# A change to a kernel

A Trainium2 kernel in raw Bass. Each change is traced through the code before it is run; then its result is given, and at the end why.

## The inputs

From the reference program:

~~~python
kernel_name = 'mk_seq_postln_d1_jaxref_r4_756a73'
_drawn_inputs = setup_inputs
def setup_inputs(seed: int=0):
    np.random.seed(seed)
    _w = jnp.asarray
    def _L0_attn_setup():
        import jax, jax.numpy as jnp
        from jax import lax
        import numpy as np
        DIM = 256
        HEADS = 16
        B, N = (2, 512)
        def sn_dense(x, W, u, sigma_param):
            v = lax.stop_gradient(W @ u)
            v = lax.stop_gradient(v / jnp.linalg.norm(v, ord=2))
            u2 = lax.stop_gradient(W.T @ v)
            u2 = lax.stop_gradient(u2 / jnp.linalg.norm(u2, ord=2))
            sigma = jnp.einsum('c,cd,d->', v, W, u2)
            return x @ (sigma_param[0] / sigma * W)
        key = jax.random.key(seed)
        ks = jax.random.split(key, 5)
        std = 0.1
        batch = jax.random.normal(ks[0], (B, N, DIM), dtype=jnp.float32)
        W_qkv = jax.random.normal(ks[1], (DIM, 3 * DIM), dtype=jnp.float32) * std
        W_proj = jax.random.normal(ks[2], (DIM, DIM), dtype=jnp.float32) * std
        u_qkv = jax.random.normal(ks[3], (3 * DIM,), dtype=jnp.float32)
        u_qkv = u_qkv / jnp.linalg.norm(u_qkv)
        u_proj = jax.random.normal(ks[4], (DIM,), dtype=jnp.float32)
        u_proj = u_proj / jnp.linalg.norm(u_proj)
        sigma_qkv = jnp.ones((1,), dtype=jnp.float32)
        sigma_proj = jnp.ones((1,), dtype=jnp.float32)
        return {'batch': batch, 'W_qkv': W_qkv, 'u_qkv': u_qkv, 'sigma_qkv': sigma_qkv, 'W_proj': W_proj, 'u_proj': u_proj, 'sigma_proj': sigma_proj}
    _L0_attn_in = _L0_attn_setup()
    def _L0_ffn_setup():
        import jax, jax.numpy as jnp
        import numpy as np
        FP8_MAX = 448.0
        key = jax.random.key(seed)
        k_x, k_w, k_b = jax.random.split(key, 3)
        B, S, IN, OUT = (4, 2048, 256, 256)
        x = jax.random.normal(k_x, (B, S, IN), dtype=jnp.float32)
        w_fp32 = jax.random.normal(k_w, (OUT, IN), dtype=jnp.float32)
        weight_fp8 = w_fp32.astype(jnp.float8_e4m3fn).astype(jnp.float32)
        bias = jax.random.normal(k_b, (OUT,), dtype=jnp.float32)
        input_scale = jnp.ones((1,), dtype=jnp.float32)
        weight_scale = jnp.ones((1,), dtype=jnp.float32)
        return {'x': x, 'weight_fp8': weight_fp8, 'bias': bias, 'input_scale': input_scale, 'weight_scale': weight_scale}
    _L0_ffn_in = _L0_ffn_setup()
    _d = {'L0_attn_batch': _L0_attn_in['batch'], 'L0_attn_W_qkv': _L0_attn_in['W_qkv'], 'L0_attn_u_qkv': _L0_attn_in['u_qkv'], 'L0_attn_sigma_qkv': _L0_attn_in['sigma_qkv'], 'L0_attn_W_proj': _L0_attn_in['W_proj'], 'L0_attn_u_proj': _L0_attn_in['u_proj'], 'L0_attn_sigma_proj': _L0_attn_in['sigma_proj'], 'L0_ffn_weight_fp8': _L0_ffn_in['weight_fp8'], 'L0_ffn_bias': _L0_ffn_in['bias'], 'L0_ffn_input_scale': _L0_ffn_in['input_scale'], 'L0_ffn_weight_scale': _L0_ffn_in['weight_scale']}
    _x0 = _d['L0_attn_batch']
    _d['L0_attn_batch'] = jax.random.normal(jax.random.fold_in(jax.random.key(seed), 1), (16, 1024, 256), dtype=_x0.dtype)
    del _x0
    return _d
def setup_inputs(seed=0):
    import zlib
    import numpy as np
    out = dict(_drawn_inputs(seed))
    spreads = {}
    factors = {}
    for name, (base, spread) in spreads.items():
        noise = np.random.default_rng([zlib.crc32(name.encode()), seed]).standard_normal(out[name].shape)
        drawn = base * np.exp(spread * noise) if base else spread * noise
        out[name] = jnp.asarray(drawn.astype(out[name].dtype))
    for name, factor in factors.items():
        out[name] = (out[name] * factor).astype(out[name].dtype)
    return out
~~~

## The kernel

This version passes the check below. Parts that the changes do not touch are left out, as marked.

~~~python
import concourse.bass as bass
from concourse import mybir
from contextlib import ExitStack
FP32 = mybir.dt.float32
BF16 = mybir.dt.bfloat16
U32 = mybir.dt.uint32
ALU = mybir.AluOpType
ACT = mybir.ActivationFunctionType
AX = mybir.AxisListType
P = 128
NB, N, D = 16, 1024, 256
H, HD = 16, 16
HG = 4
NG = H // HG
GD = HG * HD
HALF = 512
NT = N // P
HT = HALF // P
KC = D // P
SCALE = float(HD) ** -0.5
# ... lines 21 to 27 left out
ROWS = len(Q_PARTS) * HD
STACK = ROWS + 3
class Memory:
    def __init__(self, nc, ctx):
        self.nc, self.ctx = nc, ctx
    def sb(self, name, shape, dt=FP32):
        return self.ctx.enter_context(self.nc.sbuf_tensor(name, shape, dt))
    def ps(self, name, shape, dt=FP32):
        return self.ctx.enter_context(self.nc.psum_tensor(name, shape, dt))
    def sem(self, name):
        return self.ctx.enter_context(self.nc.semaphore(name))
def wait_apart(eng, passed, sem, value):
    eng.wait_ge(sem, value)
    eng.sem_inc(passed, 1)
def wait_past(eng, sem, value):
    if not isinstance(value, int) or value > 0:
        eng.wait_ge(sem, value)
def weights_block(nc, mem, W, A):
    with ExitStack() as ctx:
# ... lines 47 to 68 left out
        t_qkv = m.ps("t_qkv", [P, 2, HALF])
        t_proj = m.ps("t_proj", [P, HALF])
        n_ps = m.ps("n_ps", [P, HALF])
        ffn_ps = m.ps("ffn_ps", [P, KC, D])
        loaded = m.sem("w_loaded")
# ... lines 74 to 84 left out
        with nc.Block() as block:
            @block.sync
            def _(sp):
                for c in range(KC):
                    rows = slice(c * P, (c + 1) * P)
                    sp.dma_start(qkv_raw[:, c, :], A["W_qkv"][rows, :]).then_inc(loaded, 16)
                    sp.dma_start(proj_raw[:, c, :], A["W_proj"][rows, :]).then_inc(loaded, 16)
                    sp.dma_start(ffn_raw[:, c, :], A["weight"][rows, :]).then_inc(loaded, 16)
                sp.dma_start(u_qkv[:], A["u_qkv"].partition_broadcast(P)).then_inc(loaded, 16)
                sp.dma_start(u_proj[:], A["u_proj"].partition_broadcast(P)).then_inc(loaded, 16)
                for i, name in enumerate(("sigma_qkv", "sigma_proj", "input_scale", "weight_scale")):
                    sp.dma_start(scal[:, i:i + 1], A[name].partition_broadcast(P)).then_inc(loaded, 16)
                sp.dma_start(bias_row[:], A["bias"].partition_broadcast(1)).then_inc(loaded, 16)
                sp.wait_ge(parts_ready, 1)
                sp.wait_ge(consts, 4)
                for i in range(3):
                    sp.dma_start(W["bias3"][i:i + 1, :], bias_parts[0:1, i, :]).then_inc(bias_placed, 16)
                sp.wait_ge(bias_placed, 48)
            @block.gpsimd
            def _(pool):
                pool.memset(W["ident"][:], 0.0).then_inc(const_step, 1)
# ... lines 106 to 109 left out
                for mat in (W["ident"], W["ident_b"]):
# ... lines 111 to 123 left out
            def _(pe):
                pe.wait_ge(consts, 1)
                pe.wait_ge(loaded, 16 * loads)
                for o in range(KC):
                    for c in range(KC):
                        last = nc.tensor.transpose(ffn_ps[:, c, o * P:(o + 1) * P],
                                                   ffn_raw[:, o, c * P:(c + 1) * P], W["ident"][:])
# ... lines 131 to 145 left out
            def _(dve):
# ... lines 147 to 152 left out
                dve.wait_ge(loaded, 16 * loads)
                for i, (raw, u, n) in enumerate(((qkv_raw, u_qkv, 3 * D), (proj_raw, u_proj, D))):
                    for c in range(KC):
                        step(nc.vector.tensor_tensor_reduce(
                            out=product[:, 0:n], in0=raw[:, c, :], in1=u[:], scale=1.0, scalar=0.0,
                            op0=ALU.mult, op1=ALU.add, accum_out=wu[:, i, c:c + 1]))
                for i in range(2):
                    for c in range(KC):
                        nc.vector.tensor_copy(wu_wide[:, i, c, :], wu[:, i, c:c + 1].to_broadcast([P, P]))
                nc.vector.tensor_tensor(wu_sq[:], wu[:], wu[:], ALU.mult).then_inc(wu_ready, 1)
                dve.wait_ge(ffn_t_ready, 1)
                step(nc.vector.tensor_scalar(ffn_t[:], ffn_ps[:], scal[:, 3:4], scal[:, 2:3], ALU.mult, ALU.mult))
# ... lines 165 to 173 left out
                nc.vector.reciprocal(W["inv_input_scale"][:], scal[:, 2:3])
# ... lines 175 to 179 left out
                step(nc.vector.tensor_tensor_reduce(
                    out=product[:, 0:3 * D], in0=wtwu[:, 0:3 * D], in1=wtwu[:, 0:3 * D], scale=1.0, scalar=0.0,
                    op0=ALU.mult, op1=ALU.add, accum_out=norms[:, 0:1]))
                step(nc.vector.tensor_tensor_reduce(
                    out=product[:, 0:D], in0=wtwu[:, 3 * D:4 * D], in1=wtwu[:, 3 * D:4 * D], scale=1.0, scalar=0.0,
                    op0=ALU.mult, op1=ALU.add, accum_out=norms[:, 1:2]))
                step(nc.vector.reciprocal(ratio[:], norms[:, 0:2]))
                nc.vector.tensor_tensor(ratio[:], ratio[:], norms[:, 2:4], ALU.mult).then_inc(ratio_ready, 1)
                dve.wait_ge(root_ready, 1)
                step(nc.vector.tensor_tensor(coef[:], coef[:], scal[:, 0:2], ALU.mult))
                for c in range(KC):
                    for part in range(2):
                        nc.vector.tensor_scalar(
                            W["qk"][:, c, :, part * GD:(part + 1) * GD],
                            qkv_raw[:, c, part * D:(part + 1) * D].rearrange("p (g d) -> p g d", g=NG),
                            coef[:, 0:1], None, ALU.mult)
                    nc.vector.tensor_scalar(W["v"][:, c, :], qkv_raw[:, c, 2 * D:3 * D], coef[:, 0:1], None, ALU.mult)
                    nc.vector.tensor_scalar(W["proj"][:, c, :], proj_raw[:, c, :], coef[:, 1:2], None, ALU.mult)
def project_block(nc, W, A, S, nb):
    with ExitStack() as ctx:
        m = Memory(nc, ctx)
        x_in = [m.sb(f"p_x{h}", [P, HT, D]) for h in range(2)]
        x_t = [m.sb(f"p_xt{h}", [P, KC, HALF]) for h in range(2)]
        parts = [m.sb(f"p_parts{h}", [P, 3, NG, HALF], BF16) for h in range(2)]
        left = [m.sb(f"p_left{i}", [P, HALF]) for i in range(2)]
        v_out = [m.sb(f"p_v{h}", [P, NG, HT, GD]) for h in range(2)]
        xt_ps = [m.ps(f"p_xtp{c}", [P, HALF]) for c in range(KC)]
        qk_ps = [m.ps(f"p_qkp{i}", [P, HALF]) for i in range(2)]
        v_ps = [m.ps(f"p_vp{i}", [P, HT // 2, D]) for i in range(2)]
# ... lines 209 to 221 left out
        with nc.Block() as block:
            @block.sync
            def _(sp):
                def load(b, h):
                    rows = A["x"][bass.ds(b * N + h * HALF, HALF), :]
                    sp.dma_start(x_in[h][:], rows.rearrange("(t p) d -> p t d", p=P)).then_inc(x_loaded[h], 16)
                def store(n, b, h):
                    cols = slice(h * HALF, (h + 1) * HALF)
                    sp.wait_ge(lo_ready, NG * (n + 1))
                    for part in range(3):
                        sp.dma_start(S["qk"][bass.ds(b, 1), :, part, :, cols].rearrange("a g r n -> r (a g) n"),
                                     parts[h][:, part]).then_inc(stored[h], 16)
                    sp.wait_ge(v_copied, 2 * n + 2)
                    sp.dma_start(
                        S["v"][bass.ds(b, 1), :, :, h * HT * GD:(h + 1) * HT * GD].rearrange("a g p n -> p (a g) n"),
                        v_out[h][:].rearrange("p g t d -> p g (t d)")).then_inc(stored[h], 16)
                for h in range(2):
                    sp.sem_inc(stored[h], 16)
                    load(0, h)
                with sp.Fori(0, nb - 1) as b:
                    for h in range(2):
                        sp.wait_ge(xt_ready, KC * (2 * b + h + 1))
                        load(b + 1, h)
                        store(2 * b + h, b, h)
                for h in range(2):
                    store(2 * nb - 2 + h, nb - 1, h)
                for h in range(2):
                    sp.wait_ge(stored[h], stores * nb + 16)
            @block.tensor
            def _(pe):
                def transpose_x(n, b, h):
                    pe.wait_ge(x_loaded[h], 16 * (b + 1))
                    for c in range(KC):
                        wait_past(pe, (xt_by_act, xt_by_dve)[c], n)
                        for t in range(HT):
                            last = nc.tensor.transpose(xt_ps[c][:, t * P:(t + 1) * P],
                                                       x_in[h][:, t, c * P:(c + 1) * P], W["ident"][:])
# ... lines 259 to 280 left out
                with pe.Fori(1, nb - 1) as b:
                    for h in range(2):
                        half(2 * b + h, b, h)
                half(2 * nb - 2, nb - 1, 0)
                half(2 * nb - 1, nb - 1, 1, last_half=True)
            def over_halves(eng, half):
                for h in range(2):
                    half(h, 0, h)
                with eng.Fori(1, nb) as b:
# ... lines 290 to 292 left out
            def _(act):
                def copy_xt(n, h):
                    act.wait_ge(xt_ready, KC * n + 1)
                    wait_past(act, v_copied, 2 * (n - 1))
                    nc.scalar.activation(x_t[h][:, 0, :], xt_ps[0][:], ACT.Copy).then_inc(xt_by_act, 1)
                def half(n, b, h):
                    copy_xt(n, h)
                    wait_past(act, stored[h], stores * b + 16)
                    for g in range(NG):
                        act.wait_ge(qk_ready, NG * n + g + 1)
                        nc.scalar.activation(parts[h][:, 0, g, :], qk_ps[g % 2][:], ACT.Copy).then_inc(hi_ready, 1)
                        act.wait_ge(left_ready, NG * n + g + 1)
                        nc.scalar.activation(parts[h][:, 1, g, :], left[g % 2][:], ACT.Copy).then_inc(mid_ready, 1)
                over_halves(act, half)
            @block.vector
            def _(dve):
                def half(n, b, h):
                    dve.wait_ge(xt_ready, KC * n + 2)
                    nc.vector.tensor_copy(x_t[h][:, 1, :], xt_ps[1][:]).then_inc(xt_by_dve, 1)
                    if not isinstance(n, int) or n > 0:
# ... lines 313 to 326 left out
                copy_v(2 * nb - 1, nb - 1, 1)
# ... lines 328 to 335 left out
                over_halves(pool, half)
STEPS = [(c, kt) for c in range(2) for kt in range(HT * (c + 1))]
NS = len(STEPS)
FIRST = {c: STEPS.index((c, 0)) for c in range(2)}
# ... lines 340 to 345 stand in the diff
    c, kt = STEPS[s]
    return kt >= HT * c
N_DIAG = sum(diagonal(s) for s in range(NS))
def diag_index(s):
    return sum(diagonal(i) for i in range(s))
def step_columns(s):
    c, kt = STEPS[s]
    first = max(c * HALF, kt * P)
    return first, (c + 1) * HALF - first
def maxima_jobs():
    out = []
    for qt in range(NT):
        keys = (qt + 1) * P
# ... lines 359 to 380 stand in the diff
            out.append(("split", e[1], 0, e[3]))
        if e[0] == "max" and e[2] == len(MAXIMA) - 1:
# ... lines 383 to 389 stand in the diff
    jobs_spent = steps_spent = 0
    out = [("begin", u, 0)]
    def lay_jobs():
        nonlocal jobs_spent
# ... lines 394 to 401 stand in the diff
                out.append((kind, u + du, x))
    for s in range(NS):
        if s == SPREAD_AT:
            out.append(("spread", u, 0))
        for pair in range(2):
            out.append(("scores", u, s, pair))
            steps_spent += step_columns(s)[1]
            lay_jobs()
        if s >= LAG or not first:
            behind = (s - LAG) % NS
# ... lines 412 to 417 stand in the diff
    return out
def attend_block(nc, W, S, nb):
    loops = nb - 1
    with ExitStack() as ctx:
        m = Memory(nc, ctx)
        q_stack = [m.sb(f"a_q{i}", [P, HG, N], BF16) for i in range(NG)]
        k_stack = [m.sb(f"a_k{i}", [P, HG, N], BF16) for i in range(NG)]
        v_in = [m.sb(f"a_vin{i}", [P, NT, GD]) for i in range(2)]
        v_ones = [m.sb(f"a_v{i}", [P, NT, HG, 2 * HD]) for i in range(2)]
        probs = [m.sb(f"a_probs{i}", [P, HG, HALF]) for i in range(PROBS)]
        neg_max = m.sb("a_neg_max", [P, NT, HG])
        neg_part = m.sb("a_neg_part", [P, 2, HT, HG])
        neg_left = m.sb("a_neg_left", [P, 2, HT, HG])
# ... lines 431 to 438 stand in the diff
        stack_loaded = [m.sem(f"a_stack_loaded{i}") for i in range(NG)]
        v_loaded = [m.sem(f"a_v_loaded{i}") for i in range(2)]
        scores_ready = m.sem("a_scores_ready")
        exp_done = m.sem("a_exp_done")
        causal_done = m.sem("a_causal_done")
        values_done = m.sem("a_values_done")
        evacuated = m.sem("a_evacuated")
        ring_full = m.sem("a_ring_full")
        ring_free = m.sem("a_ring_free")
        maxima_ready = m.sem("a_maxima_ready")
# ... lines 449 to 455 stand in the diff
        v_ones_ready = m.sem("a_v_ones_ready")
        stack_load = 16 * (len(Q_PARTS) + len(K_PARTS))
        shift_load = 16 * HG
        prologue = [("begin", -1, 0), ("spread", -1, 0)]
        prologue += [("max", 0, i) for i in range(MAXIMA_HALF + 3)] + [("shift", 0, 0)]
        prologue += [("max", 0, i) for i in range(MAXIMA_HALF + 3, len(MAXIMA))]
        prologue += group_events(0, first=True)
# ... lines 463 to 469 stand in the diff
        assert at_next - at_loop == NG * JOBS and NG * JOBS % RING == 0
        def run(eng, handle):
            for e in prologue:
                handle(e, 0)
            with eng.Fori(0, loops) as it:
                for e in body:
                    handle(e, it)
            for e in epilogue:
                handle(e, loops)
        with nc.Block() as block:
            @block.sync
            def _(sp):
                def load_group(u, it):
                    b, g, buf = it + u // NG, u % NG, u % NG
                    for r in range(len(Q_PARTS)):
                        rows = slice(r * HD, (r + 1) * HD)
                        for stack, part, first in ((k_stack, K_PARTS[r], GD), (q_stack, Q_PARTS[r], 0)):
                            src = S["qk"][bass.ds(b, 1), g, part, first:first + GD, :]
                            sp.dma_start(stack[buf][rows, :, :], src.rearrange("a (h d) n -> (a d) h n", h=HG)
                                         ).then_inc(stack_loaded[buf], 16)
                    if u >= 2 or not isinstance(it, int) or it > 0:
                        sp.wait_ge(v_spread, NG * it + u - 1)
                    src = S["v"][bass.ds(b, 1), g].rearrange("a p n -> (a p) n")
                    sp.dma_start(v_in[u % 2][:].rearrange("p t d -> p (t d)"), src).then_inc(v_loaded[u % 2], 16)
                def handle(e, it):
                    kind, u, x = e[:3]
                    if kind == "begin":
# ... lines 497 to 500 left out
                        elif not (isinstance(it, int) and it == loops and ahead >= NG):
                            if isinstance(it, int) and it == 0 and u < 1:
                                load_group(ahead, it)
                            else:
                                sp.wait_ge(scores_ready, 2 * NS * (NG * it + u - 1) + 1)
                                load_group(ahead, it)
                    if kind == "shift":
                        sp.wait_ge(ring_free, NG * JOBS * it + e[3] + 1)
# ... lines 509 to 522 stand in the diff
                    kind, u, x = e[:3]
                    group = NG * it + u
                    buf = u % NG
                    start_of_all = isinstance(it, int) and it == 0 and u == 0
                    if kind == "scores":
                        s, pair = x, e[3]
                        first, cols = step_columns(s)
                        c, kt = STEPS[s]
                        if isinstance(it, int) and it == 0 and s == 0 and pair == 0:
                            pe.wait_ge(k_ones_ready, NG)
                            pe.wait_ge(v_ones_ready, 1)
                        if kt == 0 and pair == 0:
                            pe.wait_ge(shift_loaded[c], shift_load * (group + 1))
                        if not (start_of_all and s == 0):
                            pe.wait_ge(exp_done, 2 * NS * group + 2 * s + pair - 1)
                        for i in range(2):
                            h = 2 * pair + i
                            last = nc.tensor.matmul(s_ps[pair][:, i, 0:cols],
                                                    k_stack[buf][0:STACK, h, kt * P:(kt + 1) * P],
                                                    q_stack[buf][0:STACK, h, first:first + cols],
                                                    start=True, stop=True)
                        last.then_inc(scores_ready, 1)
                    if kind == "values":
                        s = x
                        c, kt = STEPS[s]
                        first, cols = step_columns(s)
                        if s == 0:
                            pe.wait_ge(v_spread, group + 1)
                        if kt == 0 and not (start_of_all and c == 0):
                            pe.wait_ge(evacuated, 2 * group + c)
                        pe.wait_ge(exp_done, 2 * NS * group + 2 * s + 2)
                        if diagonal(s):
                            pe.wait_ge(causal_done, N_DIAG * group + diag_index(s) + 1)
                        at = first - c * HALF
                        for h in range(HG):
                            last = nc.tensor.matmul(pv_ps[32 * h:32 * h + 32, at:at + cols],
# ... lines 559 to 565 stand in the diff
                            pe.wait_ge(ring_free, number - RING + 1)
                    if kind == "max":
                        if x == 0:
                            pe.wait_ge(stack_loaded[buf], stack_load * (it + u // NG + 1))
                        qt, h0, heads, k0, n = MAXIMA[x]
                        for h in range(heads):
                            masked = k0 + n == (qt + 1) * P
                            last = nc.tensor.matmul(bank[:, h * n:(h + 1) * n],
                                                    q_stack[buf][0:ROWS, h0 + h, qt * P:(qt + 1) * P],
                                                    k_stack[buf][0:ROWS, h0 + h, k0:k0 + n],
                                                    start=True, stop=not masked)
                            if masked:
                                last = nc.tensor.matmul(bank[:, (h + 1) * n - P:(h + 1) * n], W["ident_b"][:],
                                                        W["causal"][:], start=False, stop=True)
                        last.then_inc(ring_full, 1)
                    if kind == "shift":
                        pe.wait_ge(split_step, 4 * (2 * group + x + 1))
                        for t in range(HT):
                            last = nc.tensor.transpose(bank[:].bitcast(BF16)[0:3 * HG, t * P:(t + 1) * P],
# ... lines 585 to 596 stand in the diff
                def handle(e, it):
                    kind, u, x = e[:3]
                    group = NG * it + u
                    start_of_all = isinstance(it, int) and it == 0 and u == 0
                    if kind == "scores":
                        s, pair = x, e[3]
                        _, cols = step_columns(s)
                        act.wait_ge(scores_ready, 2 * NS * group + 2 * s + pair + 1)
                        if pair == 0 and not (start_of_all and s < PROBS):
                            act.wait_ge(values_done, NS * group + s - PROBS + 1)
                        nc.scalar.activation(probs[s % PROBS][:, 2 * pair:2 * pair + 2, 0:cols],
                                             s_ps[pair][:, :, 0:cols], ACT.Exp, scale=SCALE).then_inc(exp_done, 1)
                    if kind == "evacuate":
# ... lines 610 to 616 stand in the diff
                                         W["ones_b"][ROWS:STACK, 0:1].unsqueeze(2).to_broadcast([3, HG, N]),
                                         ACT.Copy).then_inc(k_ones_ready, 1)
                run(act, handle)
            @block.vector
            def _(dve):
                def handle(e, it):
# ... lines 623 to 629 stand in the diff
                    if kind == "max":
                        qt, h0, heads, k0, n = MAXIMA[x]
                        if qt == 0 and not start_of_all:
                            dve.wait_ge(split_step, 4 * (2 * group - 1))
                        heads_of = slice(h0, h0 + heads)
                        to = neg_max[:, qt, heads_of] if qt < HT else neg_part[:, k0 // HALF, qt - HT, heads_of]
                        nc.vector.tensor_reduce(to, bank[:, 0:heads * n].rearrange("p (h k) -> p h k", h=heads),
                                                AX.X, ALU.max, negate=True).then_inc(ring_free, 1)
                        if x == len(MAXIMA) - 1:
                            if not start_of_all:
                                dve.wait_ge(split_step, 4 * 2 * group)
                            dve.wait_ge(ring_free, number + 1)
                            nc.vector.tensor_tensor(neg_max[:, HT:NT, :], neg_part[:, 0], neg_part[:, 1],
                                                    ALU.min).then_inc(maxima_ready, 1)
                    if kind == "shift":
                        if not start_of_all:
# ... lines 646 to 661 stand in the diff
            @block.gpsimd
            def _(pool):
                def handle(e, it):
                    kind, u, x = e[:3]
                    group = NG * it + u
                    start_of_all = isinstance(it, int) and it == 0 and u == 0
                    if kind == "spread" and not (isinstance(it, int) and it == loops and u == NG - 1):
                        if not (isinstance(it, int) and it == 0 and u < 1):
                            pool.wait_ge(values_done, NS * group)
                        wait_apart(pool, passed, v_loaded[(u + 1) % 2], 16 * (NG // 2 * it + (u + 1) // 2 + 1))
                        nc.gpsimd.tensor_copy(v_ones[(u + 1) % 2][:, :, :, 0:HD],
                                              v_in[(u + 1) % 2][:].rearrange("p t (h d) -> p t h d", h=HG)
                                              ).then_inc(v_spread, 1)
                    if kind == "scores" and e[3] == 1 and diagonal(x):
                        wait_apart(pool, passed, exp_done, 2 * NS * group + 2 * x + 2)
                        block_ = probs[x % PROBS][:, :, 0:P]
                        nc.gpsimd.affine_select(out=block_, in_=block_, compare_op=ALU.is_ge, fill=0.0, base=0,
                                                pattern=[[0, HG], [1, P]], channel_multiplier=-1
                                                ).then_inc(causal_done, 1)
                    if kind == "split":
                        steps = 4 * (2 * group + x)
                        if not start_of_all:
                            pool.wait_ge(shift_loaded[x], shift_load * group)
                        if x == 0:
                            wait_apart(pool, passed, ring_free, NG * JOBS * it + e[3] + 1)
                        else:
                            wait_apart(pool, passed, maxima_ready, group + 1)
                        tiles = slice(x * HT, (x + 1) * HT)
                        part = [shift[:, tiles, :, i] for i in range(3)]
                        nc.gpsimd.tensor_copy(part[0], neg_max[:, tiles]).then_inc(split_step, 1)
                        pool.wait_ge(split_step, steps + 1)
                        nc.gpsimd.tensor_tensor(neg_left[:, x], neg_max[:, tiles], part[0],
                                                ALU.subtract).then_inc(split_step, 1)
                        wait_apart(pool, passed, split_step, steps + 2)
# ... lines 696 to 710 stand in the diff
        x1 = [m.sb(f"f_x1{h}", [P, HT, D]) for h in two]
        scaled = [m.sb(f"f_scaled{h}", [P, HT, D]) for h in two]
        clipped = [m.sb(f"f_clipped{h}", [P, HT, D]) for h in two]
        power = m.sb("f_power", [P, HT, D])
        magic = [m.sb(f"f_magic{h}", [P, HT, D]) for h in two]
        shifted = m.sb("f_shifted", [P, HT, D])
        x_q = [m.sb(f"f_xq{h}", [P, HT, D], BF16) for h in two]
        x_qt = [m.sb(f"f_xqt{h}", [P, KC, HALF], BF16) for h in two]
        y2 = [m.sb(f"f_y2{h}", [P, HT, D]) for h in two]
        result = [m.sb(f"f_result{h}", [P, HT, D]) for h in two]
        stats = [m.sb(f"f_stats{i}", [P, HT, 6]) for i in two]
        mean_var = [m.sb(f"f_mv{i}", [P, HT, 2]) for i in two]
        var_eps = [m.sb(f"f_ve{i}", [P, HT]) for i in two]
# ... lines 724 to 737 stand in the diff
        mv_ready = [m.sem(f"f_mv_ready{i}") for i in two]
        eps_added = [m.sem(f"f_eps_added{i}") for i in two]
        rstd_ready = [m.sem(f"f_rstd_ready{i}") for i in two]
        x1_ready = m.sem("f_x1_ready")
        scaled_ready = m.sem("f_scaled_ready")
# ... lines 743 to 751 left out
        offset_ready = [m.sem(f"f_offset_ready{i}") for i in two]
        result_ready = m.sem("f_result_ready")
        stored = [m.sem(f"f_stored{h}") for h in two]
        def run(eng, parts):
            most = 3
            def turn(b, h):
                for ahead, function in parts:
                    n = 2 * b + h + ahead
                    if not isinstance(n, int) or 0 <= n < 2 * nb:
                        function(n, b + (h + ahead) // 2, (h + ahead) % 2)
            for i in range(-most, 2):
                turn(i // 2, i % 2)
            with eng.Fori(1, nb - 2) as b:
                for h in two:
                    turn(b, h)
            for i in range(2 * nb - 4, 2 * nb + 1):
                turn(i // 2, i % 2)
        with nc.Block() as block:
            @block.sync
            def _(sp):
                def load(n, b, h):
# ... lines 773 to 794 stand in the diff
                                                    W["proj"][:, c, :], start=c == 0, stop=c == KC - 1)
                    last.then_inc(proj_ready, 1)
                def transpose_rounded(n, b, h):
                    wait_past(pe, qt_copied, n)
# ... lines 799 to 804 left out
                def linear(n, b, h):
                    wait_past(pe, y2_ready, n)
                    pe.wait_ge(qt_copied, n + 1)
                    for t in range(HT):
                        nc.tensor.matmul(ffn_ps[:, t, :], W["ones_b"][:], W["bias3"][:], start=True, stop=False)
                        for c in range(KC):
                            for part in range(3):
                                last = nc.tensor.matmul(ffn_ps[:, t, :], x_qt[h][:, c, t * P:(t + 1) * P],
# ... lines 813 to 826 stand in the diff
                    for t in range(HT):
                        last = nc.scalar.activation(x1[h][:, t, :], y1[h][:, t, :], ACT.Identity,
                                                    scale=rstd[0][:, t:t + 1], bias=offset[0][:, t:t + 1])
                    last.then_inc(x1_ready, 1)
                def scale_input(n, b, h):
                    act.wait_ge(x1_ready, n + 1)
                    wait_past(act, clipped_ready, n - 1)
                    nc.scalar.activation(scaled[h][:], x1[h][:], ACT.Copy, scale=W["inv_input_scale"][:, 0:1]
                                         ).then_inc(scaled_ready, 1)
                def copy_rounded(n, b, h):
                    act.wait_ge(qt_ready, n + 1)
                    nc.scalar.activation(x_qt[h][:], q_ps[:], ACT.Copy).then_inc(qt_copied, 1)
                def second_normalise(n, b, h):
                    act.wait_ge(offset_ready[1], n + 1)
                    act.wait_ge(stored[h], 16 * b + 16)
                    for t in range(HT):
                        last = nc.scalar.activation(result[h][:, t, :], y2[h][:, t, :], ACT.Identity,
                                                    scale=rstd[1][:, t:t + 1], bias=offset[1][:, t:t + 1])
                    last.then_inc(result_ready, 1)
# ... lines 846 to 852 stand in the diff
            @block.vector
            def _(dve):
                def row_stats(y, i, n):
                    for t in range(HT):
# ... lines 857 to 870 left out
                def add_attention(n, b, h):
                    dve.wait_ge(proj_ready, n + 1)
                    wait_past(dve, x1_ready, n - 1)
                    nc.vector.tensor_tensor(y1[h][:], proj_ps[:], x_in[h][:], ALU.add).then_inc(y1_ready, 1)
                def find_magic(n, b, h):
# ... lines 876 to 883 left out
                    nc.vector.tensor_scalar(magic[h][:], power[:], ROUND_TO_4_BITS, FP8_MIN_NORMAL * ROUND_TO_4_BITS,
                                            ALU.mult, ALU.max).then_inc(magic_ready, 1)
# ... lines 886 to 889 left out
                for h in two:
                    dve.sem_inc(stored[h], 16)
                run(dve, [(-1, add_linear), (-1, second_stats), (2, add_attention), (1, find_magic),
                          (2, first_stats)])
            @block.gpsimd
            def _(pool):
                def norm(i, n, used):
# ... lines 897 to 900 left out
                    nc.gpsimd.tensor_tensor(neg_mean[i][:], mean_var[i][:, :, 0], W["minus_one"][:], ALU.mult
# ... lines 902 to 906 left out
                    nc.gpsimd.tensor_tensor(offset[i][:], neg_mean[i][:], rstd[i][:], ALU.mult
# ... lines 908 to 920 left out
                run(pool, [(1, first_norm), (0, take_magic), (-1, second_norm), (1, add_magic)])
def layer_program(nc, x, W_qkv, u_qkv, sigma_qkv, W_proj, u_proj, sigma_proj, weight, bias, input_scale,
                  weight_scale, result, nb=NB):
    A = {"x": x.rearrange("b n d -> (b n) d"), "W_qkv": W_qkv, "u_qkv": u_qkv, "sigma_qkv": sigma_qkv,
         "W_proj": W_proj, "u_proj": u_proj, "sigma_proj": sigma_proj, "weight": weight, "bias": bias,
         "input_scale": input_scale, "weight_scale": weight_scale,
         "result": result.rearrange("b n d -> (b n) d")}
# ... lines 928 to 934 stand in the diff
        W = {
            "qk": m.sb("w_qk", [P, KC, NG, P]),
            "v": m.sb("w_v", [P, KC, D]),
            "proj": m.sb("w_proj", [P, KC, D]),
# ... lines 939 to 941 left out
            "ident": m.sb("w_ident", [P, P]),
# ... lines 943 to 950 left out
        project_block(nc, W, A, S, nb)
        attend_block(nc, W, S, nb)
        finish_block(nc, W, A, S, nb)
# ... lines 954 to 956 left out
def kernel(**inputs):
# ... lines 958 to 962 left out
    for name in INPUTS:
        a = np.ascontiguousarray(inputs[name])
        arrays[name] = a
        args.append(nc.dram_tensor(name, a.shape, mybir.dt.from_np(a.dtype), kind="ExternalInput").ap())
    args.append(nc.dram_tensor("result", [NB, N, D], FP32, kind="ExternalOutput").ap())
# ... lines 968 to 970 left out
~~~

## The check

Each version is built for the chip and then run in the instruction-level simulator with its race detector on. The run must end, and the outputs must be finite and agree with the reference within bounds. A version can fail by a data race, a semaphore race, a deadlock, NaN or inf, wrong values, a read of memory that it has not written, or a refusal by the build. The simulator fills memory that was never written with NaN and refuses most reads of bytes that still belong to an earlier tile.

## Change 1, to the kernel above

~~~diff
--- before.py
+++ after.py
@@ -340,6 +340,7 @@
 LAST = {c: FIRST[c] + HT * (c + 1) - 1 for c in range(2)}
 PROBS = 4
 LAG = 2
+DIVIDE_AFTER = 2
 SPREAD_AT = 5
 RING = 3
 def diagonal(s):
@@ -359,22 +360,22 @@
         for k0 in range(0, keys, HALF):
             n = min(HALF, keys - k0)
             per = min(HG, HALF // n)
+            if k0 and per == 2:
+                per = 1
             out += [(qt, h, per, k0, n) for h in range(0, HG, per)]
     return out
 MAXIMA = maxima_jobs()
 MAXIMA_HALF = sum(qt < HT for qt, *_ in MAXIMA)
 def job_list():
     out = [("max", 1, i) for i in range(len(MAXIMA))]
-    out.insert(23, ("out", 0, 0))
     out.insert(MAXIMA_HALF + 3, ("shift", 1, 0))
-    out.insert(10, ("out", -1, 1))
     out.insert(3, ("shift", 0, 1))
     return out
 JOBS = len(job_list())
 def number_jobs(events, start):
     out = []
     for e in events:
-        if e[0] in ("max", "shift", "out"):
+        if e[0] in ("max", "shift"):
             e, start = e + (start,), start + 1
         out.append(e)
         if e[0] == "max" and e[2] == MAXIMA_HALF - 1:
@@ -383,7 +384,7 @@
             out.append(("split", e[1], 1, e[3]))
     return out, start
 def group_events(u, first=False, last=False):
-    cost = {"max": lambda i: MAXIMA[i][2] * MAXIMA[i][4] + 64, "out": lambda c: 700, "shift": lambda c: 350}
+    cost = {"max": lambda i: MAXIMA[i][2] * MAXIMA[i][4] + 64, "shift": lambda c: 350}
     todo = job_list()
     jobs_cost = sum(cost[kind](x) for kind, _, x in todo)
     steps_cost = sum(3 * step_columns(s)[1] for s in range(NS))
@@ -394,8 +395,6 @@
         while todo and jobs_spent * steps_cost <= steps_spent * jobs_cost:
             kind, du, x = todo[0]
             missing = (du < 0 and first) or (du > 0 and last)
-            if kind == "out" and not missing and ("evacuate", u + du, x) not in out:
-                break
             todo.pop(0)
             jobs_spent += cost[kind](x)
             if not missing:
@@ -412,6 +411,8 @@
             du = 0 if s >= LAG else -1
             out.append(("values", u + du, behind))
             out += [("evacuate", u + du, c) for c in range(2) if behind == LAST[c]]
+            out += [("divide", u + du, c) for c in range(2) if (behind - DIVIDE_AFTER) % NS == LAST[c]
+                    and (s >= LAG + DIVIDE_AFTER or not first)]
         steps_spent += step_columns(s)[1]
     steps_spent = steps_cost + 1
     lay_jobs()
@@ -431,8 +432,9 @@
         shift = m.sb("a_shift", [P, NT, HG, 3], BF16)
         shift_t = [m.sb(f"a_shift_t{c}", [HG * 3, HALF], BF16) for c in range(2)]
         out_t = [m.sb(f"a_out_t{c}", [P, HALF]) for c in range(2)]
-        inv_sum = [m.sb(f"a_inv{c}", [P, HT, HG]) for c in range(2)]
-        out_n = [m.sb(f"a_out_n{c}", [P, HT, HG, HD]) for c in range(2)]
+        sums = [m.sb(f"a_sums{c}", [P, HALF]) for c in range(2)]
+        inv_sums = [m.sb(f"a_inv_sums{c}", [P, HALF]) for c in range(2)]
+        out_n = [m.sb(f"a_out_n{c}", [P, HALF]) for c in range(2)]
         s_ps = [m.ps(f"a_s{i}", [P, 2, HALF]) for i in range(2)]
         pv_ps = m.ps("a_pv", [P, HALF])
         ring = [m.ps(f"a_ring{i}", [P, HALF]) for i in range(RING)]
@@ -449,7 +451,10 @@
         split_step = m.sem("a_split_step")
         shift_loaded = [m.sem(f"a_shift_loaded{c}") for c in range(2)]
         v_spread = m.sem("a_v_spread")
-        inv_ready = m.sem("a_inv_ready")
+        sums_moved = [m.sem(f"a_sums_moved{c}") for c in range(2)]
+        sums_ones = m.sem("a_sums_ones")
+        inverted = m.sem("a_inverted")
+        divided = m.sem("a_divided")
         out_stored = [m.sem(f"a_out_stored{c}") for c in range(2)]
         passed = m.sem("a_passed")
         k_ones_ready = m.sem("a_k_ones_ready")
@@ -463,7 +468,7 @@
         body = [e for u in range(1, NG + 1) for e in group_events(u)]
         epilogue = [e for u in range(1, NG) for e in group_events(u, last=u == NG - 1)]
         epilogue += [("values", NG - 1, s) for s in range(NS - LAG, NS)]
-        epilogue += [("evacuate", NG - 1, 1), ("out", NG - 1, 1)]
+        epilogue += [("evacuate", NG - 1, 1), ("divide", NG - 1, 1)]
         prologue, at_loop = number_jobs(prologue, 0)
         body, at_next = number_jobs(body, at_loop)
         epilogue, _ = number_jobs(epilogue, at_loop)
@@ -509,14 +514,26 @@
                         for h in range(HG):
                             sp.dma_start(q_stack[u % NG][ROWS:STACK, h, x * HALF:(x + 1) * HALF],
                                          shift_t[x][3 * h:3 * h + 3, :]).then_inc(shift_loaded[x], 16)
-                    if kind == "out":
-                        sp.wait_ge(ring_free, NG * JOBS * it + e[3] + 1)
+                    group = NG * it + u
+                    if kind == "evacuate":
+                        sp.wait_ge(evacuated, 2 * group + x + 1)
+                        if not (isinstance(it, int) and it == 0 and u == 0):
+                            sp.wait_ge(divided, 2 * group + x)
+                        elif x == 0:
+                            sp.wait_ge(sums_ones, 1)
+                        for h in range(HG):
+                            sp.dma_start(sums[x][32 * h:32 * h + HD, :],
+                                         out_t[x][32 * h + HD:32 * h + 2 * HD, :]).then_inc(sums_moved[x], 16)
+                    if kind == "divide":
+                        sp.wait_ge(divided, 2 * group + x + 2)
                         b, g = it + u // NG, u % NG
-                        dst = S["out"][bass.ds(b, 1), x, :, :, g * GD:(g + 1) * GD].rearrange("a p t n -> (a p) t n")
-                        sp.dma_start(dst, out_n[x][:].rearrange("p t h d -> p t (h d)")).then_inc(out_stored[x], 16)
+                        for h in range(HG):
+                            row = g * GD + h * HD
+                            dst = S["out"][bass.ds(b, 1), x, row:row + HD, :].rearrange("a d n -> (a d) n")
+                            sp.dma_start(dst, out_n[x][32 * h:32 * h + HD, :]).then_inc(out_stored[x], 16)
                 run(sp, handle)
                 for c in range(2):
-                    sp.wait_ge(out_stored[c], 16 * NG * nb + 16)
+                    sp.wait_ge(out_stored[c], 16 * HG * NG * nb + 16)
             @block.tensor
             def _(pe):
                 def handle(e, it):
@@ -559,7 +576,7 @@
                                                     v_ones[u % 2][:, kt, h, :], probs[s % PROBS][:, h, 0:cols],
                                                     start=kt == 0, stop=s == LAST[c])
                         last.then_inc(values_done, 1)
-                    if kind in ("max", "shift", "out"):
+                    if kind in ("max", "shift"):
                         number = NG * JOBS * it + e[3]
                         bank = ring[e[3] % RING]
                         if not (isinstance(number, int) and number < RING):
@@ -585,12 +602,6 @@
                                                        shift[:, x * HT + t, :, :].rearrange("p h k -> p (h k)"),
                                                        W["ident_b"][:])
                         last.then_inc(ring_full, 1)
-                    if kind == "out":
-                        pe.wait_ge(evacuated, 2 * group + x + 1)
-                        for t in range(HT):
-                            last = nc.tensor.transpose(bank[:, t * P:(t + 1) * P], out_t[x][:, t * P:(t + 1) * P],
-                                                       W["ident"][:])
-                        last.then_inc(ring_full, 1)
                 run(pe, handle)
             @block.scalar
             def _(act):
@@ -610,7 +621,7 @@
                         c = x
                         act.wait_ge(values_done, NS * group + LAST[c] + 1)
                         if not start_of_all:
-                            act.wait_ge(inv_ready, 2 * group + c)
+                            act.wait_ge(divided, 2 * group + c)
                         nc.scalar.activation(out_t[c][:], pv_ps[:], ACT.Copy).then_inc(evacuated, 1)
                 for i in range(NG):
                     nc.scalar.activation(k_stack[i][ROWS:STACK, :, :],
@@ -623,7 +634,7 @@
                     kind, u, x = e[:3]
                     group = NG * it + u
                     start_of_all = isinstance(it, int) and it == 0 and u == 0
-                    if kind in ("max", "shift", "out"):
+                    if kind in ("max", "shift"):
                         number = NG * JOBS * it + e[3]
                         bank = ring[e[3] % RING]
                         dve.wait_ge(ring_full, number + 1)
@@ -646,16 +657,10 @@
                             dve.wait_ge(shift_loaded[x], shift_load * group)
                         nc.vector.tensor_copy(shift_t[x][:], bank[:].bitcast(BF16)[0:3 * HG, 0:HALF]
                                               ).then_inc(ring_free, 1)
-                    if kind == "out":
-                        view = bank[:].rearrange("p (t h d) -> p t h d", t=HT, h=HG)
-                        nc.vector.reciprocal(inv_sum[x][:], view[:, :, :, HD]).then_inc(inv_ready, 1)
-                        if not start_of_all:
-                            dve.wait_ge(out_stored[x], 16 * group + 16)
-                        dve.wait_ge(inv_ready, 2 * group + x + 2)
-                        nc.vector.tensor_tensor(out_n[x][:], view[:, :, :, 0:HD],
-                                                inv_sum[x][:].unsqueeze(3).to_broadcast([P, HT, HG, HD]),
-                                                ALU.mult).then_inc(ring_free, 1)
-                dve.sem_inc(inv_ready, 1)
+                    if kind == "divide":
+                        dve.wait_ge(sums_moved[x], 16 * HG * (group + 1))
+                        nc.vector.reciprocal(inv_sums[x][:], sums[x][:]).then_inc(inverted, 1)
+                dve.sem_inc(divided, 1)
                 for c in range(2):
                     dve.sem_inc(out_stored[c], 16)
                 run(dve, handle)
@@ -696,15 +701,23 @@
                         nc.gpsimd.tensor_copy(part[1], neg_left[:, x]).then_inc(split_step, 1)
                         pool.wait_ge(split_step, steps + 3)
                         nc.gpsimd.tensor_tensor(part[2], neg_left[:, x], part[1], ALU.subtract).then_inc(split_step, 1)
+                    if kind == "divide":
+                        if not start_of_all:
+                            pool.wait_ge(out_stored[x], 16 * HG * group + 16)
+                        pool.wait_ge(inverted, 2 * group + x + 1)
+                        nc.gpsimd.tensor_tensor(out_n[x][:], out_t[x][:], inv_sums[x][:], ALU.mult
+                                                ).then_inc(divided, 1)
                 for i in range(2):
                     last = nc.gpsimd.memset(v_ones[i][:, :, :, HD:2 * HD], 1.0)
                 last.then_inc(v_ones_ready, 1)
+                for c in range(2):
+                    last = nc.gpsimd.memset(sums[c][:], 1.0)
+                last.then_inc(sums_ones, 1)
                 run(pool, handle)
 def finish_block(nc, W, A, S, nb):
     with ExitStack() as ctx:
         m = Memory(nc, ctx)
         two = range(2)
-        o_in = [m.sb(f"f_o{h}", [P, HT, D]) for h in two]
         x_in = [m.sb(f"f_x{h}", [P, HT, D]) for h in two]
         o_t = [m.sb(f"f_ot{h}", [P, KC, HALF]) for h in two]
         y1 = [m.sb(f"f_y1{h}", [P, HT, D]) for h in two]
@@ -724,14 +737,11 @@
         rstd = [m.sb(f"f_rstd{i}", [P, HT]) for i in two]
         neg_mean = [m.sb(f"f_neg_mean{i}", [P, HT]) for i in two]
         offset = [m.sb(f"f_offset{i}", [P, HT]) for i in two]
-        o_ps = [m.ps(f"f_ops{c}", [P, HALF]) for c in range(KC)]
         proj_ps = m.ps("f_projps", [P, HT, D])
         q_ps = m.ps("f_qps", [P, KC, HALF], BF16)
         ffn_ps = m.ps("f_ffnps", [P, HT, D])
         passed = m.sem("f_passed")
         loaded = [m.sem(f"f_loaded{h}") for h in two]
-        ot_ready = m.sem("f_ot_ready")
-        ot_copied = m.sem("f_ot_copied")
         proj_ready = m.sem("f_proj_ready")
         y1_ready = m.sem("f_y1_ready")
         stats_ready = [m.sem(f"f_stats_ready{i}") for i in two]
@@ -773,22 +783,14 @@
                     wait_past(sp, y1_ready, n - 1)
                     src = A["x"][bass.ds(b * N + h * HALF, HALF), :]
                     sp.dma_start(x_in[h][:], src.rearrange("(t p) d -> p t d", p=P)).then_inc(loaded[h], 16)
-                    src = S["out"][bass.ds(b, 1), h].rearrange("a p t d -> (a p) t d")
-                    sp.dma_start(o_in[h][:], src).then_inc(loaded[h], 16)
+                    src = S["out"][bass.ds(b, 1), h].rearrange("a (c p) n -> (a p) c n", p=P)
+                    sp.dma_start(o_t[h][:], src).then_inc(loaded[h], 16)
                 run(sp, [(3, load)])
             @block.tensor
             def _(pe):
-                def transpose_output(n, b, h):
-                    pe.wait_ge(loaded[h], 32 * (b + 1))
-                    wait_past(pe, ot_copied, KC * n)
-                    for c in range(KC):
-                        for t in range(HT):
-                            last = nc.tensor.transpose(o_ps[c][:, t * P:(t + 1) * P],
-                                                       o_in[h][:, t, c * P:(c + 1) * P], W["ident"][:])
-                        last.then_inc(ot_ready, 1)
                 def project(n, b, h):
                     wait_past(pe, y1_ready, n)
-                    pe.wait_ge(ot_copied, KC * (n + 1))
+                    pe.wait_ge(loaded[h], 32 * (b + 1))
                     for t in range(HT):
                         for c in range(KC):
                             last = nc.tensor.matmul(proj_ps[:, t, :], o_t[h][:, c, t * P:(t + 1) * P],
@@ -813,14 +815,9 @@
                                                         W["ffn"][:, part, c, :], start=False,
                                                         stop=(c, part) == (KC - 1, 2))
                     last.then_inc(ffn_ready, 1)
-                run(pe, [(2, project), (0, transpose_rounded), (3, transpose_output), (0, linear)])
+                run(pe, [(2, project), (0, transpose_rounded), (0, linear)])
             @block.scalar
             def _(act):
-                def copy_output(n, b, h):
-                    wait_past(act, proj_ready, n - 1)
-                    for c in range(KC):
-                        act.wait_ge(ot_ready, KC * n + c + 1)
-                        nc.scalar.activation(o_t[h][:, c, :], o_ps[c][:], ACT.Copy).then_inc(ot_copied, 1)
                 def first_normalise(n, b, h):
                     act.wait_ge(offset_ready[0], n + 1)
                     wait_past(act, y2_ready, n - 1)
@@ -846,7 +843,7 @@
                     act.wait_ge(result_ready, n + 1)
                     dst = A["result"][bass.ds(b * N + h * HALF, HALF), :]
                     act.dma_start(dst.rearrange("(t p) d -> p t d", p=P), result[h][:]).then_inc(stored[h], 16)
-                run(act, [(1, first_normalise), (1, scale_input), (0, copy_rounded), (3, copy_output),
+                run(act, [(1, first_normalise), (1, scale_input), (0, copy_rounded),
                           (-1, second_normalise)])
                 for h in two:
                     act.wait_ge(stored[h], 16 * nb + 16)
@@ -928,7 +925,7 @@
     S = {
         "qk": nc.dram_tensor("scratch_qk", [nb, NG, 3, P, N], BF16, kind="Internal").ap(),
         "v": nc.dram_tensor("scratch_v", [nb, NG, P, NT * GD], FP32, kind="Internal").ap(),
-        "out": nc.dram_tensor("scratch_out", [nb, 2, P, HT, D], FP32, kind="Internal").ap(),
+        "out": nc.dram_tensor("scratch_out", [nb, 2, D, HALF], FP32, kind="Internal").ap(),
     }
     with ExitStack() as ctx:
         m = Memory(nc, ctx)
~~~

### Trace

1. The diff, hunk by hunk.
   - Adds `DIVIDE_AFTER = 2`.
   - `maxima_jobs` gives `per = 1` when `k0 and per == 2`. `job_list` loses its two "out" inserts, and `number_jobs` and the costs drop "out".
   - `group_events` loses the `break` and gains "divide" events.
   - Attend buffers: `sums`, `inv_sums` and `out_n`, each [P, 512] twice. Semaphores: `sums_moved[c]`, `sums_ones`, `inverted`, `divided`, replacing `inv_ready`.
   - The epilogue ends with `("divide", NG - 1, 1)`.
   - Sync: at "evacuate", four DMAs `out_t` to `sums`; at "divide", four DMAs `out_n` to DRAM. Final wait is 16·HG·NG·nb+16.
   - Tensor: the "out" transposes go. Scalar waits on `divided`. Vector does the reciprocal, GpSimd the multiply and the `sums` memsets.
   - `finish_block`: `o_in`, `o_ps` and the `ot_*` semaphores go; the load writes `o_t` directly.
   - `scratch_out` becomes [nb, 2, D, HALF].

2. Job count. The assert wants NG·JOBS divisible by 3. qt 0 to 3 give 1+2+4+4 = 11 jobs, so MAXIMA_HALF = 11. qt 4 gives 4+1. qt 5 has n=256 at k0=512, now one head each, so 4+4. qt 6 and 7 give 8 each. The total is 40, plus 2 shifts = 42. 4·42 = 168 = 3·56, so ring indices stay aligned over trips and the assert holds. Before the change it was 38+4 = 42, the same number.

3. Step constants. HT=4, so STEPS has 4 entries for c=0 and 8 for c=1, and NS=12. FIRST = {0:0, 1:4}, LAST = {0:3, 1:11}. LAG=2.

4. Events of `group_events(u)`. At step s, `behind = (s - LAG) % NS` and `du = 0 if s >= LAG else -1`.
   - s=1: behind=11, du=-1, giving ("evacuate", u-1, 1).
   - s=5: behind=3, du=0, giving ("evacuate", u, 0).
   - Divide c=0 needs (behind-2)%12 = 3, so behind=5, s=7, du=0: ("divide", u, 0), two steps after its evacuation.
   - Divide c=1 needs (behind-2)%12 = 11, so behind=1, s=3.
   
   Which group does that last one name? s=3 is not below LAG, so du=0 and the event is ("divide", u, 1). The evacuation two steps earlier was for u-1. In group 0 the clause `s >= LAG + DIVIDE_AFTER or not first` is 3 >= 4, false, so nothing is emitted there.

5. The event order is then: group 0: evacuate(0,0) at s=5, divide(0,0) at s=7. Group 1 (first body group, it=0): evacuate(0,1) at s=1, divide(1,1) at s=3, evacuate(1,0) at s=5, divide(1,0) at s=7. Group 2: evacuate(1,1) at s=1. No event divide(0,1) exists, and divide(1,1) precedes evacuate(1,1) in every engine's list. Could semaphore counts still let it pass?

6. Sync, by hand.
   - evacuate(0,0): waits `evacuated` 1 and `sums_ones` 1, and issues 4 DMAs, `sums_moved[0]` = 64.
   - divide(0,0): waits `divided` >= 2.
   - evacuate(0,1): waits `evacuated` >= 2; both branches skip the rest; `sums_moved[1]` = 64.
   - divide(1,1): `sp.wait_ge(divided, 2 * group + x + 2)` = 5.

   `divided` starts at 1 from `dve.sem_inc(divided, 1)` and reaches 2 after divide(0,0) on GpSimd.

7. Vector, by hand. divide(0,0) waits `sums_moved[0]` >= 64, then `inverted` = 1. Next is divide(1,1): `dve.wait_ge(sums_moved[x], 16 * HG * (group + 1))` = 64·2 = 128. Only 64 has been posted on `sums_moved[1]`. The second 64 belongs to Sync's evacuate(1,1), in group 2, behind Sync's wait for `divided` >= 5.

8. GpSimd, by hand. divide(0,0) waits `inverted` >= 1 and multiplies, so `divided` = 2. divide(1,1) waits `out_stored[1]` >= 64+16 = 80 first. `out_stored[1]` holds only the 16 of `dve.sem_inc`, since no store of c=1 has been issued. GpSimd blocks. Sync needs GpSimd, Vector needs Sync, and GpSimd needs Sync and Vector. The ring closes with `divided` at 2. Scalar then stalls too: evacuate(1,0) needs `divided` >= 2 and passes, but exponentials depend on scores and the masks GpSimd would supply. No other line increments these semaphores.

9. Could something surface before that? The memsets of `sums` precede `sums_ones`, which Sync takes before the first DMA into `sums[0]`; the DMA fills rows 32h to 32h+15 and the ones fill the rest, so the [P, 512] reciprocal reads only written bytes. `out_t` rows are all written by the scalar copy of `pv_ps`, covered by the values matmuls over 4·32 partitions. The pool's read of `out_t[0]` follows `inverted`, hence `sums_moved`, hence `evacuated`. Both initial increments run on Vector before its divides, ordered before GpSimd's and Sync's later ones.

10. Build side. The new GpSimd operands are SBUF only; the Trainium skill's PSUM page bars GpSimd from PSUM, and `out_t`, `inv_sums` and `out_n` avoid it. The DMA partition ranges step through dim 0. Attend grows by about 10 KiB: stacks 64, probs 32, v buffers 12, output buffers 16 and small ones, roughly 127 KiB plus weights, far below the skill's 208 KiB. The load pattern "a (c p) n -> (a p) c n" has the form of the `load_group` pattern "a (h d) n -> (a d) h n", with a of size 1.

11. Finish. `load` waits `y1_ready` >= n-1, so add_attention(n-2) is done, and that waited on `proj_ready` n-1: the projection has left `o_t[h]`. `project` waits 32·(b+1), both DMAs' full count. Rows c·128+p match the feature order g·64+h·16+d of the stores. This part holds.

12. Weighing. The one fault found is certain on every schedule: divide for c=1 is labelled with the current group instead of the previous one, and waits for data whose transfer lies later in the same queues. It is met in the first body trip, before any output. The forecast is a run that stops with Sync, Vector and GpSimd waiting on one another.

Verdict before the run: it deadlocks (chance of passing: 2 in 100).

### Result

The version deadlocked.

~~~text
DeadlockException: Deadlock detected!
simulate(): machine quiescent with 7 timeline(s) still parked — deadlock:
  Core 0: SP waits for PL, PL waits for SP.
  The program has branches, so an instruction said to be still to come may never run.
  Core 0: SP is stuck at I-8505 (FusedRegOps, just before kernel.py:533): a_divided (Sem147) is 2 and must be >= 5. PL I-6692 (TensorTensor, kernel.py:708) would add 1, but comes 1 instruction after I-8606, where PL is stuck; 14 more instructions would add to it.
  Core 0: PL is stuck at I-8606 (FusedRegOps, just before kernel.py:708): a_out_stored1 (Sem149) is 16 and must be >= 80. SP I-1063 (DMACopy, kernel.py:533) would add 16, but comes 1 instruction after I-8505, where SP is stuck; 31 more instructions would add to it.
  Core 0: DVE is stuck at I-5644 (Reciprocal, kernel.py:662): a_sums_moved1 (Sem144) is 64 and must be >= 128. SP I-1048 (DMACopy, kernel.py:525) adds 16 on each pass of its loop, and SP is stuck in that loop at I-8505; 31 more instructions would add to it.
  Core 0: PE is stuck at I-8568 (FusedRegOps, just before kernel.py:601): a_ring_free (Sem137) is 95 and must be >= 96. DVE I-5591 (TensorReduce, kernel.py:647) adds 1 on each pass of its loop, and DVE is stuck in that loop at I-5644; 252 more instructions would add to it.
  Core 0: ACT is stuck at I-4671 (Activation, kernel.py:618): a_scores_ready (Sem131) is 35 and must be >= 36. PE I-2014 (Matmult, kernel.py:557) adds 1 on each pass of its loop, and PE is stuck in that loop at I-8568; 167 more instructions would add to it.
~~~

## Trying a fix

Steps 4 to 8 of the trace found this fault: divide(1,1) stands where divide(0,1) belongs. Hence SP needs `a_divided` 5 and has 2, PL needs `a_out_stored1` 80 and has 16, and DVE needs `a_sums_moved1` 128 and has 64. PE and ACT stall behind them.

~~~diff
--- before.py
+++ after.py
@@ -412,4 +412,5 @@
             out.append(("values", u + du, behind))
             out += [("evacuate", u + du, c) for c in range(2) if behind == LAST[c]]
+            du = 0 if s >= LAG + DIVIDE_AFTER else -1
             out += [("divide", u + du, c) for c in range(2) if (behind - DIVIDE_AFTER) % NS == LAST[c]
                     and (s >= LAG + DIVIDE_AFTER or not first)]
~~~

At s=3 the event now names u-1, so each divide follows its own evacuation by two steps. For divide(0,1), Vector needs 64, GpSimd needs 16, and Sync needs 3: all are supplied by earlier events. The epilogue still closes the last half once. The patch adds no memory or semaphore. The remaining risk is a race or a wrong value in the new store and load path; recounted, that path holds. Chance of passing: 87 in 100.

The patched version passed the check.

The run confirms the label cure for the check; the patched version was not run on a chip. The patch adds no wait and gives up no part of the change. Two claims in the forecast are too wide. "each divide follows its own evacuation by two steps" fails for the last c=1 divide, which directly follows its evacuation in `epilogue`. In "all are supplied by earlier events", Sync's third count of `divided` comes from the same event on GpSimd, and GpSimd's 16 comes from the `dve.sem_inc(out_stored[c], 16)` that stands before all events.

## Why change 1 failed

The rule is in the code: each engine's queue runs in order, so no wait may need, directly or through waits in other queues, an increment that stands behind it. The label of a delayed event must come from the whole delay, `LAG + DIVIDE_AFTER`, and not from `LAG` alone. Before the change, "out" carried its own offset, `("out", -1, 1)`, and the `break` in `lay_jobs` held it until its evacuation was in the list. A chip would hang too: the Trainium skill's page on debugging hangs names unsatisfiable semaphore waits as a cause (not run).

The trace in hindsight. The forecast was right. Step 4 decided it, by finding `("divide", u, 1)` at s=3 against an evacuation for u-1; steps 6 to 8 reach the counts of the three closing waits.

Step 6 is false in "both branches skip the rest": this event is in the `Fori` body, where `it` is not an int, so Sync does wait for `divided` >= 2·0+1 = 1, already met. Step 8 is false in saying Scalar's "evacuate(1,0) needs `divided` >= 2 and passes": ACT stops earlier, at `scores_ready` 35 against 36, the scores of s=5, pair 1. PE is held there by `ring_free` 95 against 96, which Vector would raise, and not by "the masks GpSimd would supply".

The patched version settles steps 2, 10 and 11 for the check.

To carry over. When a software-pipelined event list gains a stage with its own delay, work out the group label from the total delay, and check for each half that the new event stands after the event it consumes in the list that all queues follow.
